# A change to a kernel

A Trainium2 kernel in raw Bass. Each change is traced through the code before it is run; then its result is given, and at the end why.

## The inputs

The reference program's inputs, by name, type and shape:

~~~text
x: float32 [8, 256, 512]
ctx_2048: float32 [8, 256, 512]
g_xattn: float32 [1]
g_ffn: float32 [1]
L0_xattn_Wq: float32 [256, 256]
L0_xattn_bq: float32 [256]
L0_xattn_Wk: float32 [256, 256]
L0_xattn_bk: float32 [256]
L0_xattn_Wv: float32 [256, 256]
L0_xattn_bv: float32 [256]
L0_xattn_Wo: float32 [256, 256]
L0_xattn_bo: float32 [256]
L0_ffn_gate_w: float32 [12, 512]
L0_ffn_w1: float32 [12, 320, 512]
L0_ffn_w2: float32 [12, 512, 320]
L0_ffn_w3: float32 [12, 320, 512]
~~~

## The kernel

This version passes the check below. Parts that the changes do not touch are left out, as marked.

~~~python
from contextlib import ExitStack
import concourse.bass as bass
from concourse import mybir
ALU = mybir.AluOpType
ACT = mybir.ActivationFunctionType
AX_X = mybir.AxisListType.X
F32 = mybir.dt.float32
F16 = mybir.dt.float16
I32 = mybir.dt.int32
U32 = mybir.dt.uint32
U16 = mybir.dt.uint16
P = 128
EPS = 1e-5
class At:
    def __init__(self, i, mul, add):
        self.i, self.mul, self.add = i, mul, add
    def value(self, k=1, c=0):
        if self.i is None:
            return k * self.add + c
        return self.i * (k * self.mul) + (k * self.add + c)
    def before(self, n):
        return At(self.i, self.mul, self.add - n)
def wait(eng, sem, at, k, c=0, alone=None):
    if at.i is None and k * at.add + c <= 0:
        return
    assert k * at.add + c > 0, "a wait against nothing in a loop's first round"
    value = at.value(k, c)
    if alone is not None and at.i is not None:
        value = eng.to_reg(value)
        eng.wait_ge(alone, 1)
    eng.wait_ge(sem, value)
class Signals:
    def __init__(self, sem):
# ... lines 34 to 53 left out
        self.on = sem("on")
# ... lines 55 to 61 left out
        self.top = sem("top")
        self.turned = sem("turned")
        self.shift = sem("shift")
        self.shst = sem("shst")
        self.shld = sem("shld")
def flamingo_kernel(nc, x, ctx_in, g_xattn, g_ffn, WqT, bq, WkT, bk, WvT, bv, WoT, bo, gateT, wall, out):
    B, C, T = x.shape
    H, DK = 16, C // 16
    CT, TT = C // P, T // P
    NE = gateT.shape[1]
    WCOL = wall.shape[2]
    FT = 3
    F = (WCOL - FT * T) // (2 * TT)
    assert -(-F // P) == FT
    FL = F - (FT - 1) * P
    TOP = 2
    TOK = B * C
    NT = TOK // P
    TILES = (TOP * TOK + NE * (P - 1)) // P
    SCALE = DK ** -0.5
    ZW = H * T // P
    G = H // 2
    SHIFT = 64.0
    PARTS = 3
    GROUPS, GH = H // 4, 4
    RING = 4
    UM = H * TT // 2
    Z_LEAST, Z_MOST = 1e-20, 1e30
    HOT = TOP * NT // 4
    LO = 2048.0
    TR = 4
    LAG = 2
    PIECES = 4
    EB = 4
    HB = 2 * (FT - 1) + 1
    assert 2 * FL == P
    W2 = TT * 2 * F
    WS, HS = 256.0, 16.0
    WQ = WCOL // 4
    q_dram = nc.dram_tensor("q_parts", [2, C, T], F16).ap()
    k_dram = nc.dram_tensor("k_parts", [2, C, T], F16).ap()
    z_dram = nc.dram_tensor("inverse_sums", [GH, GROUPS, T], F32).ap()
    shift_dram = nc.dram_tensor("shift_rows", [H, T], F16).ap()
    xn_dram = nc.dram_tensor("tokens_normed", [TOK, 2 * T], F16).ap()
    w_dram = nc.dram_tensor("weight_parts", [NE, P, 2, WCOL], F16).ap()
    x_v = x.rearrange("b (m p) t -> b p m t", p=P)
    c_v = ctx_in.rearrange("b (m p) t -> b p m t", p=P)
    out_v = out[0:TOK].rearrange("(b m p) t -> b p m t", b=B, p=P)
    top = ExitStack()
    with top:
        def sb(name, shape, dt=F32, stack=top):
            return stack.enter_context(nc.sbuf_tensor(name, shape, dt))
        def sem(name):
            return top.enter_context(nc.semaphore(name))
        res = sb("residual", [P, NT * T])
        ident = sb("ident", [P, P])
        ident16 = sb("ident16", [P, P], F16)
        ones = sb("ones", [P, P])
        below = sb("below", [P, P])
        gate = sb("gate", [P, TT, NE])
        lgT = sb("lgT", [NE, C])
        logits = sb("logits", [P, NT * NE])
        rows = sb("rows", [1, 2 * C + 2])
        cols = sb("cols", [P, 4 * CT + 5])
        ok = sb("ok", [P, ZW])
        ok_min = sb("ok_min", [P, 1])
        bad = sb("bad", [P, 1], U16)
        maxima = sb("maxima", [P, H * TT])
        shift_t = sb("shift_t", [H * TT, P], F16)
# ... lines 131 to 141 left out
        Q = [sb(f"Q{i}", [P, G, T], F16, att) for i in range(2)]
        K = [sb(f"K{i}", [P, G, T], F16, att) for i in range(2)]
        V = [sb(f"V{i}", [P, TT, H, 2 * DK], F32, att) for i in range(2)]
# ... lines 145 to 157 left out
        on = kf
# ... lines 159 to 175 left out
        W = sb("W", [P, EB * 2 * WCOL], F16)
# ... lines 177 to 186 left out
        upto_et = sb("upto_et", [P, NE * NT])
        prev_et = sb("prev_et", [P, NE * NT])
        tot_f = sb("tot_f", [P, NE])
        tot_i = sb("tot_i", [P, NE], I32)
        ntl_i = sb("ntl_i", [P, NE], I32)
        ntl = sb("ntl", [P, NE])
        endt = sb("endt", [P, NE])
        startt = sb("startt", [P, NE])
        slot_e = sb("slot_e", [P, NT, NE])
        slot_m = sb("slot_m", [P, TOP, NT, NE])
        slot_f = sb("slot_f", [P, TOP * NT])
        slot_i = sb("slot_i", [P, TOP * NT], I32)
        til_i = sb("til_i", [P, TOP * NT], I32)
        row_i = sb("row_i", [P, TOP * NT], I32)
        til_f = sb("til_f", [P, TOP * NT])
        row_f = sb("row_f", [P, TOP * NT])
        row_hot = sb("row_hot", [P, TOP * NT, P], F16)
        til_tok = sb("til_tok", [P, TOP * NT, 2, TILES], F16)
        til_w = sb("til_w", [P, TOP * NT, 2, TILES], F16)
        w_hi = sb("w_hi", [P, TOP * NT], F16)
        w_rest = sb("w_rest", [P, TOP * NT])
        w_lo = sb("w_lo", [P, TOP * NT], F16)
        slot_tok = sb("slot_tok", [P, TILES], U32)
        slot_out = sb("slot_out", [P, TILES], U32)
        slot_w = sb("slot_w", [P, TILES])
        slot_pad = sb("slot_pad", [P, TILES])
        spare = sb("spare", [P, 2])
        le = sb("le", [P, TILES, NE])
        et_f = sb("et_f", [P, TILES])
        table = sb("table", [P, TILES + NE], U16)
        xg = [sb(f"xg{i}", [P, 2 * T], F16) for i in range(TR)]
        xT = [sb(f"xT{i}", [P, 2 * TT, P], F16) for i in range(2)]
        act1 = [sb(f"act1_{i}", [P, F]) for i in range(2)]
        hh = [sb(f"hh{i}", [P, F]) for i in range(2)]
        hs = [sb(f"hs{i}", [P, 2 * F], F16) for i in range(2)]
        hT = [sb(f"hT{i}", [P, HB, P], F16) for i in range(2)]
        yo = [sb(f"yo{i}", [P, T]) for i in range(TR)]
        S = [top.enter_context(nc.psum_tensor(f"S{i}", [P, 2 * T], F32)) for i in range(2)]
        O = [top.enter_context(nc.psum_tensor(f"O{i}", [P, T], F32)) for i in range(2)]
        MA = top.enter_context(nc.psum_tensor("MA", [P, T], F32))
        MC = top.enter_context(nc.psum_tensor("MC", [P, T], F32))
        h1_ps, h3_ps = S[0][:, 0:F], S[0][:, T:T + F]
        xt_ps, ht_ps = S[1][:, 0:T].bitcast(F16), S[1][:, T:2 * T].bitcast(F16)
        y_ps = O[0]
        bq_c, bk_c, bo_c = (cols[:, n * CT:(n + 1) * CT] for n in range(3))
        bog_c = cols[:, 3 * CT:4 * CT]
        tg_c = cols[:, 4 * CT:4 * CT + 2]
        tgs_c = cols[:, 4 * CT + 4:4 * CT + 5]
        bv_r = rows[:, 0:C]
        g_r = rows[:, 2 * C:2 * C + 2]
        fast = Signals(lambda name: sem("f_" + name))
        slow = Signals(lambda name: sem("g_" + name))
        s_okall = sem("s_okall")
        s_oksum = sem("s_oksum")
        s_bad = sem("s_bad")
        s_rows = [sem(f"s_rows{i}") for i in range(2)]
        s_done = sem("s_done")
        def both_runs(eng, attention):
            attention(eng, fast, False)
            eng.wait_ge(s_bad, 1)
            with eng.If(eng.value_load(bad[0:1, 0:1], min_val=0, max_val=1) > 0):
                attention(eng, slow, True)
        NCONST2 = 3 + 3 + 1
# ... lines 250 to 263 left out
        A_USES = {n: k for k, n in enumerate(("k0", "k1", "q0", "q1", "v0", "v1"))}
        C_USES = {n: k for k, n in enumerate(("o0", "o1", "t0", "t1", "lg", "lt"))}
        NA, NCU = len(A_USES), len(C_USES)
        EXTRA = {3: "k0", 4: "k1", 5: "q0", 7: "q1", 8: "o0", 9: "v0", 10: "o1", 11: "v1", 12: "t0", 13: "t1",
                 14: "lg", 15: "lt"}
        ON_AT, XN2_AT, SPLIT_AT = 6, 11, 6
        OZ = 16 * 4 * GH
        VS = GROUPS * TT
        def quarters(t):
            if t.i is None and t.add == 0:
                steps, experts = (4, 8, 11, 12), (0,)
            elif t.i is None and t.add == 1:
                steps, experts = (0, 2, 4, 6, 8, 10, 12, 14), (1, 2)
            elif t.i is None and t.add == B:
                steps, experts = (0, 2, 4, 6, 8, 10, 12, 13), (NE - 3, NE - 2)
            elif t.i is None and t.add == B + 1:
                steps, experts = (7, 7), (NE - 1,)
            else:
                steps, experts = (0, 5, 9, 12), (t.before(-1),)
            experts = [e if isinstance(e, At) else At(None, 0, e) for e in experts]
            return [(v, experts[n // 4], n % 4) for n, v in enumerate(steps)]
        def slots(eng, slot):
            slot(eng, At(None, 0, 0), 0, True, False, False)
            slot(eng, At(None, 0, 1), 1, True, True, False)
            with eng.Fori(0, (B - 2) // 2) as i:
                slot(eng, At(i, 2, 2), 0, True, True, True)
                slot(eng, At(i, 2, 3), 1, True, True, True)
            slot(eng, At(None, 0, B), 0, False, True, True)
            slot(eng, At(None, 0, B + 1), 1, False, False, True)
# ... lines 293 to 296 left out
        s_tok = sem("s_tok")
        s_table = sem("s_table")
        s_wr = sem("s_wr")
        s_wf = [sem(f"s_wf{i}") for i in range(2)]
        s_whi, s_wlo = sem("s_whi"), sem("s_wlo")
        s_wst = [sem(f"s_wst{i}") for i in range(2)]
        s_hi = sem("s_hi")
        s_lo = sem("s_lo")
        s_xg = [sem(f"s_xg{i}") for i in range(TR)]
        s_xt = sem("s_xt")
        s_xT = sem("s_xT")
        s_h1 = sem("s_h1")
        s_h = sem("s_h")
        s_silu = sem("s_silu")
        s_hh = sem("s_hh")
        s_ht = sem("s_ht")
        s_hT = sem("s_hT")
        s_y = sem("s_y")
        s_yo = sem("s_yo")
        def tiles(eng, step):
            first = TR - 1
            rounds = (TILES - first - 1) // TR
            for n in range(first):
                step(eng, At(None, 0, n), n)
            with eng.Fori(0, rounds) as i:
                for n in range(first, first + TR):
                    step(eng, At(i, TR, n), n)
            for n in range(first + rounds * TR, TILES):
                step(eng, At(None, 0, n), n)
        def load_expert(eng, e):
            flat = w_dram[e].rearrange("p h n -> p (h n)")
            step = 2 * WCOL // PIECES
            for n in range(PIECES):
                at = (e % EB) * 2 * WCOL + n * step
                eng.dma_start(W[:, at:at + step], flat[:, n * step:(n + 1) * step]).then_inc(s_wr, 16)
        s_add = sem("s_add")
        s_landed = sem("s_landed")
        s_stored = sem("s_stored")
        s_spare = sem("s_spare")
        ranks, hots = [0], []
        block = top.enter_context(nc.Block())
        @block.sync
        def _(sp):
            sp.dma_start(w4[:, 0, :, :], WkT.rearrange("(k p) n -> p k n", p=P)).then_inc(s_const, 16)
            def attention(sp, g, guard):
                sp.sem_inc(g.oz, 16)
                sp.sem_inc(g.xnst, 16)
                def load_batch(b, par):
                    sp.dma_start(ctx_sb[par][:, :, :],
                                 c_v[bass.ds(b.value(), 1)].rearrange("b p m t -> p (b m) t")).then_inc(g.xc, 16)
                    sp.dma_start(res[:, bass.ds(b.value(CT * T), CT * T)].rearrange("p (m t) -> p m t", m=CT),
                                 x_v[bass.ds(b.value(), 1)].rearrange("b p m t -> p (b m) t")).then_inc(g.xc, 16)
                def slot(sp, t, par, a, b_, c):
                    if b_ and guard:
                        bb = t.before(1)
                        wait(sp, g.shld, bb, 32, 0, s_bog)
                        wait(sp, g.shift, bb, 1, 1, s_bog)
                        sp.dma_start(shift_dram.rearrange("h (n p) -> (h n) p", p=P), shift_t[:, :])\
                            .then_inc(g.shst, 16)
                        wait(sp, g.shst, bb, 16, 16, s_bog)
                        for s in range(2):
                            row = 64 * s + PARTS * DK
                            sp.dma_start(Q[1 - par][row:row + 1, :, :],
                                         shift_dram.rearrange("(a g s) t -> s a g t", s=2, a=1)[s]).then_inc(g.shld, 16)
                    if a:
                        wait(sp, g.xc, t, 32, 0, s_bog)
# ... lines 363 to 411 left out
            both_runs(sp, attention)
            sp.sem_inc(s_stored, 1)
            sp.wait_ge(s_pool_c, 5)
            for n in range(TT):
# ... lines 416 to 418 left out
            for e in range(EB // 2, NE):
                if e == EB:
                    sp.wait_ge(s_table, 2)
                if e >= EB:
                    end = sp.value_load(table[0:1, TILES + e - EB:TILES + e - EB + 1], min_val=1,
                                        max_val=TILES + 1)
                    sp.wait_ge(s_y, end)
                if e == NE - 1:
                    for n in range(2):
                        sp.wait_ge(s_wst[n], 16 * 2 * NE)
                sp.wait_ge(s_wr, 16 * PIECES * e)
                load_expert(sp, e)
            sp.wait_ge(s_wr, 16 * PIECES * NE)
        @block.gpsimd
        def _(pool):
# ... lines 434 to 453 left out
                def lo_part(b, parts, f, hi, lo):
                    wait(pool, hi, b, 1, 1)
                    pool.tensor_tensor(parts[:, 1], f[:, :, :], parts[:, 0], ALU.subtract).then_inc(lo, 1)
                def slot(pool, t, par, a, b_, c):
                    if a:
                        pool.wait_ge(s_pool_c, 5)
                        lo_part(t, cs, ctx_sb[par], g.ch, g.cl)
                        wait(pool, g.mv, t, CT, CT, s_pool_c)
                        pool.tensor_scalar(veps[:, :], mv[:, :, 1], EPS, None, ALU.add).then_inc(g.veps, 1)
                        wait(pool, g.veps, t, 1, 1)
                        pool.tensor_tensor(rstd[:, :], veps[:, :], neg_half[:, :], ALU.pow).then_inc(g.rstd, 1)
                        lo_part(t, xs, xn, g.xh, g.xl)
                        lo_part(t, ks, kf, g.kh, g.kl)
                    if c:
                        lo_part(t.before(2), os_, on, g.oh, g.ol)
                    if a:
                        lo_part(t, qs, qf, g.qh, g.ql)
                    if c:
                        bc = t.before(2)
                        wait(pool, g.mv2, bc, CT, CT, s_pool_c)
                        pool.tensor_scalar(veps2[:, :], mv2[:, :, 1], EPS, None, ALU.add).then_inc(g.veps2, 1)
                        wait(pool, g.veps2, bc, 1, 1)
                        pool.tensor_tensor(rstd2[:, :], veps2[:, :], neg_half[:, :], ALU.pow).then_inc(g.rstd2, 1)
                        wait(pool, g.x2h, bc, 1, 1)
                        pool.tensor_tensor(xs2[:, 1], xn2[:, :, :], xs2[:, 0], ALU.subtract).then_inc(g.x2l, 1)
                slots(pool, slot)
            both_runs(pool, attention)
            pool.wait_ge(s_hot, 1)
            for n, values in enumerate((w_hi, w_lo)):
                pool.tensor_tensor(til_w[:, :, n, :], til_tok[:, :, 0, :],
                                   values[:, :].unsqueeze(2).to_broadcast([P, TOP * NT, TILES]), ALU.mult)\
                    .then_inc(s_tilw, 1)
            pool.sem_inc(s_landed, TR)
            pool.wait_ge(s_tok, 1)
            def gather(j):
                if j >= TR:
                    pool.wait_ge(s_xt, j - TR + 1)
                pool.indirect_dma_start(out=xg[j % TR][:, :], out_offset=None, in_=xn_dram[:, :],
                                        in_offset=bass.IndirectOffsetOnAxis(ap=slot_tok[:, j:j + 1], axis=0))\
                    .then_inc(s_xg[j % TR], 16)
            def add(j):
                pool.wait_ge(s_yo, j + 1)
                if j >= 1:
                    pool.wait_ge(s_add, 16 * j)
                    pool.sem_inc(s_landed, 1)
                pool.indirect_dma_start(out=out[:, :],
                                        out_offset=bass.IndirectOffsetOnAxis(ap=slot_out[:, j:j + 1], axis=0),
                                        in_=yo[j % TR][:, :], in_offset=None, compute_op=ALU.add)\
                    .then_inc(s_add, 16)
            for j in range(TR):
                gather(j)
            pool.wait_ge(s_tok, 2)
            pool.wait_ge(s_spare, 16 * TT)
            pool.wait_ge(s_stored, 1)
            for j in range(TILES + LAG):
                if j + TR < TILES:
                    gather(j + TR)
                if j >= LAG:
                    add(j - LAG)
            pool.wait_ge(s_add, 16 * TILES)
        @block.scalar
        def _(act):
            act.dma_start(bv_r, bv.rearrange("(a n) -> a n", a=1)).then_inc(s_rowc, 16)
            for n, g_ in enumerate((g_xattn, g_ffn)):
                act.dma_start(g_r[:, n:n + 1], g_.rearrange("(a n) -> a n", a=1)).then_inc(s_rowc, 16)
            for dst, src in ((bq_c, bq), (bk_c, bk), (bo_c, bo)):
                act.dma_start(dst, src).then_inc(s_const2, 16)
            for n, src in enumerate((WqT, WvT, WoT)):
                act.dma_start(w4[:, n + 1, :, :], src.rearrange("(k p) n -> p k n", p=P)).then_inc(s_const2, 16)
            act.dma_start(gate[:, :, :], gateT.rearrange("(k p) n -> p k n", p=P)).then_inc(s_const2, 16)
            act.wait_ge(s_bias, 2)
            act.activation(tg_c, cols[:, 4 * CT + 2:4 * CT + 4], ACT.Tanh).then_inc(s_tanh, 1)
            def shift_rows(stacks, factor):
                for r0 in (64 * s + 32 for s in range(2)):
                    act.activation(stacks[0][r0:r0 + 32, :, :].rearrange("p g t -> p (g t)"),
                                   ones[r0:r0 + 32, 0:1].to_broadcast([32, G * T]), ACT.Copy, scale=factor)\
                        .then_inc(s_rows[0], 1)
            def load_quarter(e, c):
                act.dma_start(wf[c % 2][:, :], wall[bass.ds(e.value(), 1), :, c * WQ:(c + 1) * WQ]
                              .rearrange("e p n -> p (e n)")).then_inc(s_wf[c % 2], 16)
            def store_quarter(e, c):
                wait(act, s_wlo, e, 4, c + 1, s_bias)
                act.dma_start(w_dram[bass.ds(e.value(), 1), :, :, c * WQ:(c + 1) * WQ]
                              .rearrange("e p h n -> p (e h) n"), wp[c % 2][:, :, :]).then_inc(s_wst[c % 2], 16)
                e, c = (e, c + 2) if c < 2 else (e.before(-1), c - 2)
                if e.i is not None or e.add < NE:
                    load_quarter(e, c)
            def attention(act, g, guard):
                if not guard:
                    act.wait_ge(g.xc, 32)
# ... lines 544 to 547 left out
                def slot(act, t, par, a, b_, c):
                    splits = [] if guard else quarters(t)
                    if not b_:
                        for _, e, c in splits:
# ... lines 552 to 554 left out
                    for u in range(2 * VS):
# ... lines 556 to 558 left out
                        for v, e, c in splits:
                            if u == 2 * min(v + 2, VS - 1) + 1:
                                store_quarter(e, c)
                slots(act, slot)
# ... lines 563 to 567 left out
            for e in range(EB // 2):
                if e >= 1:
                    act.wait_ge(s_wr, 16 * PIECES * e)
                load_expert(act, e)
            act.wait_ge(s_wexp, 1)
            act.activation(el[:, :], dl[:, :], ACT.Exp).then_inc(s_wexp, 1)
            act.activation(warm[:, :], ones[:, 0:1], ACT.Silu)
            def gate_tile(act, j, n):
                wait(act, s_h1, j, 1, 1)
                if n >= 2:
                    wait(act, s_hh, j, 1, -1)
                act.activation(act1[n % 2][:, :], h1_ps, ACT.Silu, scale=1.0 / WS).then_inc(s_silu, 1)
            def hi_part(act, j, n):
                wait(act, s_hh, j, 1, 1)
                if n >= 2:
                    wait(act, s_ht, j, 1, -1)
                act.activation(hs[n % 2][:, 0:F], hh[n % 2][:, :], ACT.Copy).then_inc(s_hi, 1)
            def weigh(act, j, n):
                wait(act, s_y, j, 1, 2)
                wait(act, s_landed, j, 1, 1)
                act.activation(yo[n % TR][:, :], y_ps[:, :], ACT.Copy, scale=slot_w[:, bass.ds(j.value(), 1)])\
                    .then_inc(s_yo, 1)
            def step(act, j, n):
                gate_tile(act, j, n)
                hi_part(act, j, n)
                if n >= 1:
                    weigh(act, j.before(1), n - 1)
                if j.i is None and 1 <= j.add <= 2:
                    store_quarter(At(None, 0, NE - 1), j.add + 1)
# ... lines 597 to 600 left out
        def _(dve):
            def split_projections(ns):
                for n in ns:
                    dve.tensor_scalar(w4s[:, 0, n], w4[:, n], WS, None, ALU.mult).then_inc(s_w4, 1)
                    dve.wait_ge(s_w4, 2 * n + 1)
                    dve.scalar_tensor_tensor(out=w4s[:, 1, n], in0=w4[:, n], scalar=WS, in1=w4s[:, 0, n],
                                             op0=ALU.mult, op1=ALU.subtract).then_inc(s_w4, 1)
            dve.wait_ge(s_const, 16)
            split_projections((0,))
# ... lines 610 to 613 left out
            def done(ins):
                steps[0] += 1
                ins.then_inc(s_r, 1)
                return steps[0]
            def then(n):
                dve.wait_ge(s_r, n)
            def best(sem_best, n0, n1):
                for n in range(n0, n1):
                    dve.max(top8[:, n, :], logits[:, n * NE:(n + 1) * NE]).then_inc(sem_best, 1)
                dve.wait_ge(sem_best, n1 - n0)
                for n in range(n0, n1):
                    dve.max_index(idx8[:, n, :], top8[:, n, :], logits[:, n * NE:(n + 1) * NE]).then_inc(sem_best, 1)
                dve.wait_ge(sem_best, 2 * (n1 - n0))
            def split_quarter(e, c):
                wait(dve, s_wf[c % 2], e, 16 * 2, 16 * (c // 2 + 1), s_tanh)
                wait(dve, s_wst[c % 2], e, 16 * 2, 16 * (c // 2), s_tanh)
                dve.tensor_scalar(wp[c % 2][:, 0], wf[c % 2][:, :], WS, None, ALU.mult).then_inc(s_whi, 1)
                wait(dve, s_whi, e, 4, c + 1)
                dve.scalar_tensor_tensor(out=wp[c % 2][:, 1], in0=wf[c % 2][:, :], scalar=WS,
                                         in1=wp[c % 2][:, 0], op0=ALU.mult, op1=ALU.subtract).then_inc(s_wlo, 1)
            def attention(dve, g, guard):
                dve.sem_inc(g.c_free, 1)
# ... lines 636 to 639 left out
                def rest(b, m, n=1):
                    return res[:, bass.ds(b.value(CT * T, m * T), n * T)]
                def slot(dve, t, par, a, b_, c):
                    bb, bc = t.before(1), t.before(2)
                    if b_ and guard:
                        wait(dve, g.turned, bb, 1)
                        for u in range(UM):
                            wait(dve, g.raw, bb, UM, u + 1)
                            dve.tensor_reduce(maxima[:, 2 * u:2 * u + 2],
                                              S[u % 2][:, :].rearrange("p (n t) -> p n t", n=2), AX_X, ALU.max)\
                                .then_inc(g.top, 1)
                        wait(dve, g.turned, bb, 1, 1)
                        wait(dve, g.shst, bb, 16)
                        dve.tensor_scalar(shift_t[:, :], O[0][0:H * TT, 0:P], -1.0 / SHIFT, None, ALU.mult)\
# ... lines 654 to 662 left out
                    if c:
                        wait(dve, g.zl, bc, 16, 16)
                        if not guard:
                            for n, (bound, op) in enumerate(((Z_LEAST, ALU.is_ge), (Z_MOST, ALU.is_le))):
                                wait(dve, g.ok, bc, 2, 1 + n)
                                dve.scalar_tensor_tensor(out=ok[:, :], in0=zl[:, :], scalar=bound,
                                                         in1=ok[:, :], op0=op, op1=ALU.mult).then_inc(g.ok, 1)
                        dve.reciprocal(zr[:, :], zl[:, :]).then_inc(g.rz, 1)
                        if not (a or b_) and not guard:
                            dve.wait_ge(g.ok, 2 * B + 1)
                            dve.tensor_reduce(ok_min[:, :], ok[:, :], AX_X, ALU.min).then_inc(s_okall, 1)
                            dve.wait_ge(s_oksum, 1)
                            dve.tensor_scalar(bad[:, :], MC[:, 0:1], P - 0.5, None, ALU.is_lt).then_inc(s_bad, 1)
# ... lines 676 to 687 left out
                    for v in range(VS):
# ... lines 689 to 693 left out
                        if t.i is None and t.add == 0 and not guard and v == SPLIT_AT:
                            split_projections((2, 3))
                            dve.wait_ge(s_tanh, 1)
                            dve.tensor_scalar(bog_c, bo_c, tg_c[:, 0:1], None, ALU.mult).then_inc(s_bog, 1)
                            dve.tensor_scalar(tgs_c, tg_c[:, 0:1], 1.0 / WS, None, ALU.mult).then_inc(s_bog, 1)
                            dve.wait_ge(s_bog, 2)
                        if t.i is None and t.add == 0 and not guard and v == 2:
                            dve.wait_ge(s_const2, 16 * NCONST2)
                            split_projections((1,))
                        if a and v == 2:
                            wait(dve, g.rstd, t, 1, 1)
                            wait(dve, g.xl, t, 1)
                            for m in range(CT):
                                dve.tensor_scalar(xn[:, m, :], rest(t, m), mv[:, m, 0:1], rstd[:, m:m + 1],
                                                  ALU.subtract, ALU.mult).then_inc(g.xn, 1)
                            wait(dve, g.xn, t, CT, CT)
                            dve.tensor_copy(xs[:, 0], xn[:, :, :]).then_inc(g.xh, 1)
                        if c and v == ON_AT:
                            wait(dve, g.oz, bc, OZ, OZ + 16)
                            wait(dve, g.ol, bc, 1, 1)
                            if a:
                                wait(dve, g.kl, t, 1, 1)
                            dve.tensor_tensor(on[:, :, :], oc[:, :, :], zc[:, :, :], ALU.mult).then_inc(g.on, 1)
                            wait(dve, g.on, bc, 1, 2)
                            dve.tensor_copy(os_[:, 0], on[:, :, :]).then_inc(g.oh, 1)
# ... lines 719 to 743 left out
                        if c and what in C_USES:
                            wait(dve, g.c_full, bc, NCU, C_USES[what] + 1)
                            if what[0] == "o":
                                m = int(what[1])
                                wait(dve, g.xb, bc, CT, m + 1)
                                dve.scalar_tensor_tensor(out=rest(bc, m), in0=MC[:, :], scalar=tgs_c,
                                                         in1=rest(bc, m), op0=ALU.mult, op1=ALU.add).then_inc(g.c_free, 1)
                            elif what[0] == "t":
                                dve.tensor_copy(xT2[:, int(what[1]), :], MC[:, :]).then_inc(g.c_free, 1)
# ... lines 753 to 764 left out
                        if c and v == XN2_AT:
                            wait(dve, g.rstd2, bc, 1, 1)
                            wait(dve, g.xnst, bc, 16, 16)
                            for m in range(CT):
                                dve.tensor_scalar(xn2[:, m, :], rest(bc, m), mv2[:, m, 0:1], rstd2[:, m:m + 1],
                                                  ALU.subtract, ALU.mult).then_inc(g.xn2, 1)
                            wait(dve, g.xn2, bc, CT, CT)
                            dve.tensor_copy(xs2[:, 0], xn2[:, :, :]).then_inc(g.x2h, 1)
# ... lines 773 to 783 left out
            both_runs(dve, attention)
            dve.sem_inc(s_done, 1)
            dve.wait_ge(s_done, 2)
            best(s_best, NT - CT, NT)
            dve.tensor_tensor(dl[:, :], top8[:, :, 1], top8[:, :, 0], ALU.subtract).then_inc(s_wexp, 1)
            last = done(dve.tensor_copy(idxf[:, :, :], idx8[:, :, 0:TOP].rearrange("p n k -> p k n")))
            then(last)
            dve.wait_ge(s_num, 6)
            e_row = iota_f[:, 0:NE].unsqueeze(1).to_broadcast([P, NT, NE])
            for k in range(TOP):
                last = done(dve.tensor_tensor(onehot[:, k], e_row, idxf[:, k].unsqueeze(2).to_broadcast([P, NT, NE]),
                                              ALU.is_equal))
            then(last)
            ranks[0] = done(dve.tensor_tensor(picks[:, :, :], onehot[:, 0], onehot[:, 1], ALU.add))
            dve.wait_ge(s_wexp, 2)
            last = done(dve.tensor_scalar(el1[:, :], el[:, :], 1.0, None, ALU.add))
            then(last)
            last = done(dve.reciprocal(cw[:, 0], el1[:, :]))
            then(last)
            last = done(dve.tensor_tensor(cw[:, 1], cw[:, 0], el[:, :], ALU.mult))
            then(last)
            last = done(dve.tensor_scalar(cwg[:, :, :], cw[:, :, :], tg_c[:, 1:2], None, ALU.mult))
            then(last)
            last = done(dve.tensor_copy(w_hi[:, :], cwg[:, :, :].rearrange("p k n -> p (k n)")))
            then(last)
            last = done(dve.tensor_tensor(w_rest[:, :], cwg[:, :, :].rearrange("p k n -> p (k n)"), w_hi[:, :],
                                          ALU.subtract))
            then(last)
            last = done(dve.tensor_scalar(w_lo[:, :], w_rest[:, :], LO, None, ALU.mult))
            for n, sign in enumerate((-1.0, 1.0)):
                last = done(dve.tensor_scalar(spare[:, n:n + 1], tok_f[:, 0:1], float(TOK), sign, ALU.add, ALU.mult))
            dve.wait_ge(s_rank, 1)
            last = done(dve.tensor_copy(count_et[:, :].rearrange("p (e n) -> p e n", e=NE),
                                        MC[:, 0:NT * NE].rearrange("p (n e) -> p e n", e=NE)))
            then(last)
            last = done(dve.tensor_tensor_scan(upto_et[:, :], keep_et[:, :], count_et[:, :], 0.0, ALU.mult, ALU.add))
            then(last)
            last = done(dve.tensor_tensor(prev_et[:, :], upto_et[:, :], count_et[:, :], ALU.subtract))
            last = done(dve.tensor_scalar(tot_f[:, :], upto_et[:, NT - 1::NT], float(P - 1), None, ALU.add))
            then(last)
            last = done(dve.tensor_copy(tot_i[:, :], tot_f[:, :]))
            then(last)
            last = done(dve.tensor_scalar(ntl_i[:, :], tot_i[:, :], 7, None, ALU.logical_shift_right))
            then(last)
            last = done(dve.tensor_copy(ntl[:, :], ntl_i[:, :]))
            then(last)
            last = done(dve.tensor_tensor_scan(endt[:, :], ones[:, 0:NE], ntl[:, :], 0.0, ALU.mult, ALU.add))
            then(last)
            last = done(dve.tensor_tensor(startt[:, :], endt[:, :], ntl[:, :], ALU.subtract))
            then(last)
            last = done(dve.scalar_tensor_tensor(
                out=prev_et[:, :].rearrange("p (e n) -> p e n", e=NE),
                in0=startt[:, :].unsqueeze(2).to_broadcast([P, NE, NT]), scalar=float(P),
                in1=prev_et[:, :].rearrange("p (e n) -> p e n", e=NE), op0=ALU.mult, op1=ALU.add))
            then(last)
            last = done(dve.tensor_tensor(slot_e[:, :, :], MA[:, 0:NT * NE].rearrange("p (n e) -> p n e", e=NE),
                                          prev_et[:, :].rearrange("p (e n) -> p n e", e=NE), ALU.add))
            then(last)
            for k in range(TOP):
                last = done(dve.tensor_tensor(slot_m[:, k], onehot[:, k], slot_e[:, :, :], ALU.mult))
            then(last)
            last = done(dve.tensor_reduce(slot_f[:, :], slot_m[:, :, :, :].rearrange("p k n e -> p (k n) e"), AX_X,
                                          ALU.add))
            then(last)
            last = done(dve.tensor_copy(slot_i[:, :], slot_f[:, :]))
            then(last)
            last = done(dve.tensor_scalar(til_i[:, :], slot_i[:, :], 7, None, ALU.logical_shift_right))
            last = done(dve.tensor_scalar(row_i[:, :], slot_i[:, :], P - 1, None, ALU.bitwise_and))
            then(last)
            last = done(dve.tensor_copy(til_f[:, :], til_i[:, :]))
            last = done(dve.tensor_copy(row_f[:, :], row_i[:, :]))
            then(last)
            PAIRS = TOP * NT
            last = done(dve.tensor_tensor(til_tok[:, :, 0, :], iota_f[:, 0:TILES].unsqueeze(1).to_broadcast([P, PAIRS, TILES]),
                                          til_f[:, :].unsqueeze(2).to_broadcast([P, PAIRS, TILES]), ALU.is_equal))
            then(last)
            dve.sem_inc(s_hot, 1)
            last = done(dve.tensor_tensor(til_tok[:, :, 1, :], til_tok[:, :, 0, :],
                                          tok_f[:, :].unsqueeze(2).to_broadcast([P, PAIRS, TILES]), ALU.mult))
            for n in range(0, PAIRS, HOT):
                hots.append(done(dve.tensor_tensor(
                    row_hot[:, n:n + HOT, :], iota_f[:, :].unsqueeze(1).to_broadcast([P, HOT, P]),
                    row_f[:, n:n + HOT].unsqueeze(2).to_broadcast([P, HOT, P]), ALU.is_equal)))
            dve.wait_ge(s_tab, 1)
            tab = MC[:, 0:2 * TILES].rearrange("p (k n) -> p k n", k=2)
            dve.tensor_copy(slot_tok[:, :], tab[:, 1]).then_inc(s_tok, 1)
            last = done(dve.tensor_scalar(slot_pad[:, :], tab[:, 0], spare[:, 0:1], spare[:, 1:2], ALU.mult, ALU.add))
            then(last)
            dve.tensor_tensor(slot_out[:, :], tab[:, 1], slot_pad[:, :], ALU.add).then_inc(s_tok, 1)
            last = done(dve.tensor_tensor(le[:, :, :], endt[:, :].unsqueeze(1).to_broadcast([P, TILES, NE]),
                                          iota_f[:, 0:TILES].unsqueeze(2).to_broadcast([P, TILES, NE]), ALU.is_le))
            then(last)
            last = done(dve.tensor_reduce(et_f[:, :], le[:, :, :], AX_X, ALU.add))
            then(last)
            last = done(dve.tensor_scalar(et_f[:, :], et_f[:, :], float(NE - 1), None, ALU.min))
            then(last)
            dve.tensor_scalar(table[:, TILES:TILES + NE], endt[:, :], 1.0, None, ALU.add).then_inc(s_table, 1)
            dve.tensor_scalar(table[:, 0:TILES], et_f[:, :], 1.0, 16.0 * PIECES, ALU.add, ALU.mult).then_inc(s_table, 1)
            dve.wait_ge(s_tab, 2)
            last = done(dve.tensor_scalar(slot_w[:, :], MA[:, TILES:2 * TILES], 1.0 / (LO * WS * HS), None, ALU.mult))
            then(last)
            dve.scalar_tensor_tensor(out=slot_w[:, :], in0=MA[:, 0:TILES], scalar=1.0 / (WS * HS), in1=slot_w[:, :],
                                     op0=ALU.mult, op1=ALU.add).then_inc(s_tok, 1)
            def x_out(dve, j, n):
                wait(dve, s_xt, j, 1, 1)
                if n >= 2:
                    wait(dve, s_h, j, 1, -1)
                dve.tensor_copy(xT[n % 2][:, :, :], xt_ps.rearrange("p (k n) -> p k n", n=P)).then_inc(s_xT, 1)
            def step(dve, j, n):
                par = n % 2
                wait(dve, s_silu, j, 1, 1)
                if n >= 1:
                    wait(dve, s_ht, j, 1, -1)
                wait(dve, s_h, j, 1, 1)
                dve.scalar_tensor_tensor(out=hh[par][:, :], in0=h3_ps, scalar=HS / WS, in1=act1[par][:, :],
                                         op0=ALU.mult, op1=ALU.mult).then_inc(s_hh, 1)
                if n < TILES - 1:
                    x_out(dve, At(j.i, j.mul, j.add + 1), n + 1)
                wait(dve, s_hi, j, 1, 1)
                dve.tensor_tensor(hs[par][:, F:F + FL], hh[par][:, F - FL:F], hs[par][:, F - FL:F], ALU.subtract)
                dve.tensor_tensor(hs[par][:, F + FL:2 * F], hh[par][:, 0:F - FL], hs[par][:, 0:F - FL], ALU.subtract)\
                    .then_inc(s_lo, 1)
                wait(dve, s_ht, j, 1, 1)
                if n >= 2:
                    wait(dve, s_y, j, 1)
                dve.tensor_copy(hT[par][:, :, :], ht_ps[:, 0:HB * P].rearrange("p (k n) -> p k n", n=P))\
                    .then_inc(s_hT, 1)
                if j.i is None and j.add < 2:
                    split_quarter(At(None, 0, NE - 1), j.add + 2)
            x_out(dve, At(None, 0, 0), 0)
            tiles(dve, step)
        @block.tensor
        def _(pe):
            pe.wait_ge(s_rowc, 16 * 3)
# ... lines 918 to 921 left out
            def attention(pe, g, guard):
# ... lines 923 to 935 left out
                def row_maxima(b, par):
# ... lines 937 to 949 left out
                    wait(pe, g.os, b, GROUPS, 0, s_bias)
                    pe.transpose(O[0][0:H * TT, 0:P], maxima[:, :], ident[:, :]).then_inc(g.turned, 1)
                    wait(pe, g.shld, b, 32, 32)
                def values(b, par, v):
# ... lines 954 to 966 left out
                PASSES = ((0, 0), (1, 0), (0, 1))
                def project(t, par, what):
# ... lines 969 to 972 left out
                    if what[0] == "v":
                        for i in range(2):
                            st = 2 * m + i
                            for n, (wp_, xp) in enumerate(PASSES):
                                for k in range(CT):
                                    last = pe.matmul(MA[:, i * C:(i + 1) * C], cs[:, xp, k, st * P:(st + 1) * P],
                                                     w4s[:, wp_, 2, k, :], start=(n == 0 and k == 0),
                                                     stop=(n == len(PASSES) - 1 and k == CT - 1))
                    else:
                        w, src, hi, lo = (1, xs, g.xh, g.xl) if what[0] == "q" else (0, cs, g.ch, g.cl)
                        last = three(MA, w, m, src, t, hi, lo, m == 0, 1)
                    last.then_inc(g.a_full, 1)
                def three(bank, w, m, src, b, hi, lo, first, c):
                    for n, (wp_, xp) in enumerate(PASSES):
                        if first and n == 0:
                            if w == 3 and b.i is not None:
                                pe.wait_ge(s_w4, 8)
                            wait(pe, hi, b, 1, 1)
                        if first and xp == 1:
                            wait(pe, lo, b, 1, c)
                        for k in range(CT):
                            last = pe.matmul(bank[:, :], w4s[:, wp_, w, k, m * P:(m + 1) * P], src[:, xp, k, :],
                                             start=(n == 0 and k == 0), stop=(n == len(PASSES) - 1 and k == CT - 1))
                    return last
                def output(b, what):
                    wait(pe, g.c_free, b, NCU, C_USES[what] + 1, s_bias if what == "lt" else None)
                    if what[0] == "o":
                        m = int(what[1])
# ... lines 1001 to 1058 left out
            last.then_inc(s_tab, 1)
            pe.wait_ge(s_table, 2)
            pe.sem_inc(s_y, 1)
            def turn_x(j, n):
                pe.wait_ge(s_xg[n % TR], At(j.i, j.mul // TR, j.add // TR).value(16, 16))
                wait(pe, s_xT, j, 1)
                for k in range(2 * TT):
                    last = pe.transpose(xt_ps[:, k * P:(k + 1) * P], xg[n % TR][:, k * P:(k + 1) * P], ident16[:, :])
                last.then_inc(s_xt, 1)
            def weights_of(j):
                one = 16 * PIECES
                landed = pe.value_load(table[0:1, bass.ds(j.value(), 1)], min_val=one, max_val=one * NE)
                return landed, ((landed - one) & (one * (EB - 1))) * (2 * WCOL // one)
            def hidden(j, par, off):
                for n, (ps, full) in enumerate(((h1_ps, s_h1), (h3_ps, s_h))):
                    for k in range(TT):
                        for xp, w in ((0, 0), (0, 1), (1, 0)):
                            last = pe.matmul(ps, xT[par][:, xp * TT + k, :],
                                             W[:, bass.ds(off + (w * WCOL + (2 * k + n) * F), F)],
                                             start=(k == 0 and (xp, w) == (0, 0)),
                                             stop=(k == TT - 1 and (xp, w) == (1, 0)))
                    last.then_inc(full, 1)
            def turn_h(j, par):
                wait(pe, s_lo, j, 1, 1)
                wait(pe, s_hT, j, 1)
                for k in range(HB):
                    c = (F + FL if k % 2 else 0) + k // 2 * P if k < HB - 1 else F - FL
                    last = pe.transpose(ht_ps[:, k * P:(k + 1) * P], hs[par][:, c:c + P], ident16[:, :])
                last.then_inc(s_ht, 1)
            def down(j, par, off):
                wait(pe, s_hT, j, 1, 1)
                wait(pe, s_yo, j, 1)
                products = [(2 * k + hp, P, k, w) for k in range(FT - 1) for hp, w in ((0, 0), (0, 1), (1, 0))]
                products += [(HB - 1, FL, FT - 1, 1), (HB - 1, P, FT - 1, 0)]
                for n, (block, rows_, k, w) in enumerate(products):
                    last = pe.matmul(y_ps[:, :], hT[par][0:rows_, block, :],
                                     W[0:rows_, bass.ds(off + (w * WCOL + W2 + k * T), T)],
                                     start=(n == 0), stop=(n == len(products) - 1))
                last.then_inc(s_y, 1)
# ... lines 1098 to 1114 left out
def kernel(**inputs):
# ... lines 1116 to 1120 left out
    NE, F, T = w1.shape
    FT = -(-F // P)
# ... lines 1123 to 1139 left out
    args = [nc.dram_tensor(k, v.shape, mybir.dt.from_np(v.dtype), kind="ExternalInput").ap()
            for k, v in arrays.items()]
    B, C, T = a["x"].shape
    out = nc.dram_tensor("out", [B * C + P, T], F32, kind="ExternalOutput").ap()
# ... lines 1144 to 1147 left out
~~~

## The check

Each version is built for the chip and then run in the instruction-level simulator with its race detector on. The run must end, and the outputs must be finite and agree with the reference within bounds. A version can fail by a data race, a semaphore race, a deadlock, NaN or inf, wrong values, a read of memory that it has not written, or a refusal by the build. The simulator fills memory that was never written with NaN and refuses most reads of bytes that still belong to an earlier tile.

## Change 1, to the kernel above

~~~diff
--- before.py
+++ after.py
@@ -91,6 +91,7 @@
     LO = 2048.0
     TR = 4
     LAG = 2
+    DEEP = 3
     PIECES = 4
     EB = 4
     HB = 2 * (FT - 1) + 1
@@ -214,6 +215,10 @@
         le = sb("le", [P, TILES, NE])
         et_f = sb("et_f", [P, TILES])
         table = sb("table", [P, TILES + NE], U16)
+        et_c = sb("et_c", [P, TILES])
+        turned = sb("turned", [P, 2, TILES])
+        unused = sb("unused", [P, TILES])
+        turns = sb("turns", [P, TILES], U16)
         xg = [sb(f"xg{i}", [P, 2 * T], F16) for i in range(TR)]
         xT = [sb(f"xT{i}", [P, 2 * TT, P], F16) for i in range(2)]
         act1 = [sb(f"act1_{i}", [P, F]) for i in range(2)]
@@ -329,7 +334,8 @@
             for n in range(PIECES):
                 at = (e % EB) * 2 * WCOL + n * step
                 eng.dma_start(W[:, at:at + step], flat[:, n * step:(n + 1) * step]).then_inc(s_wr, 16)
-        s_add = sem("s_add")
+        s_add = [sem(f"s_add{i}") for i in range(TR)]
+        s_turns = sem("s_turns")
         s_landed = sem("s_landed")
         s_stored = sem("s_stored")
         s_spare = sem("s_spare")
@@ -492,25 +498,38 @@
                                         in_offset=bass.IndirectOffsetOnAxis(ap=slot_tok[:, j:j + 1], axis=0))\
                     .then_inc(s_xg[j % TR], 16)
             def add(j):
-                pool.wait_ge(s_yo, j + 1)
-                if j >= 1:
-                    pool.wait_ge(s_add, 16 * j)
+                if j >= DEEP:
+                    pool.wait_ge(s_add[(j - DEEP) % TR], 16 * ((j - DEEP) // TR + 1))
                     pool.sem_inc(s_landed, 1)
+                if 1 <= j < TR + DEEP - 1:
+                    pool.wait_ge(s_yo, j + 1)
+                    pool.wait_ge(s_add[(j - 1) % TR], 16 * ((j - 1) // TR + 1))
+                elif j >= 1:
+                    turn = pool.value_load(turns[0:1, j:j + 1], min_val=0, max_val=3)
+                    behind1 = pool.to_reg((turn & 1) * 16 + 16 * ((j - 1) // TR))
+                    behind2 = pool.to_reg((turn & 2) * 8 + 16 * ((j - 2) // TR))
+                    pool.wait_ge(s_yo, j + 1)
+                    pool.wait_ge(s_add[(j - 1) % TR], behind1)
+                    pool.wait_ge(s_add[(j - 2) % TR], behind2)
+                else:
+                    pool.wait_ge(s_yo, 1)
                 pool.indirect_dma_start(out=out[:, :],
                                         out_offset=bass.IndirectOffsetOnAxis(ap=slot_out[:, j:j + 1], axis=0),
                                         in_=yo[j % TR][:, :], in_offset=None, compute_op=ALU.add)\
-                    .then_inc(s_add, 16)
+                    .then_inc(s_add[j % TR], 16)
             for j in range(TR):
                 gather(j)
             pool.wait_ge(s_tok, 2)
             pool.wait_ge(s_spare, 16 * TT)
             pool.wait_ge(s_stored, 1)
+            pool.wait_ge(s_turns, 1)
             for j in range(TILES + LAG):
                 if j + TR < TILES:
                     gather(j + TR)
                 if j >= LAG:
                     add(j - LAG)
-            pool.wait_ge(s_add, 16 * TILES)
+            for n in range(TR):
+                pool.wait_ge(s_add[n], 16 * len(range(n, TILES, TR)))
         @block.scalar
         def _(act):
             act.dma_start(bv_r, bv.rearrange("(a n) -> a n", a=1)).then_inc(s_rowc, 16)
@@ -875,15 +894,25 @@
             then(last)
             last = done(dve.tensor_reduce(et_f[:, :], le[:, :, :], AX_X, ALU.add))
             then(last)
-            last = done(dve.tensor_scalar(et_f[:, :], et_f[:, :], float(NE - 1), None, ALU.min))
+            last = done(dve.tensor_scalar(et_c[:, :], et_f[:, :], float(NE - 1), None, ALU.min))
             then(last)
             dve.tensor_scalar(table[:, TILES:TILES + NE], endt[:, :], 1.0, None, ALU.add).then_inc(s_table, 1)
-            dve.tensor_scalar(table[:, 0:TILES], et_f[:, :], 1.0, 16.0 * PIECES, ALU.add, ALU.mult).then_inc(s_table, 1)
+            dve.tensor_scalar(table[:, 0:TILES], et_c[:, :], 1.0, 16.0 * PIECES, ALU.add, ALU.mult).then_inc(s_table, 1)
             dve.wait_ge(s_tab, 2)
             last = done(dve.tensor_scalar(slot_w[:, :], MA[:, TILES:2 * TILES], 1.0 / (LO * WS * HS), None, ALU.mult))
             then(last)
             dve.scalar_tensor_tensor(out=slot_w[:, :], in0=MA[:, 0:TILES], scalar=1.0 / (WS * HS), in1=slot_w[:, :],
                                      op0=ALU.mult, op1=ALU.add).then_inc(s_tok, 1)
+            last = done(dve.tensor_scalar(unused[:, :], et_f[:, :], NE - 0.5, None, ALU.is_gt))
+            for n in range(2):
+                last = done(dve.tensor_tensor(turned[:, n, 2:TILES], et_f[:, 2:TILES], et_f[:, 1 - n:TILES - 1 - n],
+                                              ALU.is_gt))
+            then(last)
+            for n in range(2):
+                last = done(dve.tensor_tensor(turned[:, n, 2:TILES], turned[:, n, 2:TILES], unused[:, 2:TILES], ALU.max))
+            then(last)
+            dve.scalar_tensor_tensor(out=turns[:, 2:TILES], in0=turned[:, 1, 2:TILES], scalar=2.0,
+                                     in1=turned[:, 0, 2:TILES], op0=ALU.mult, op1=ALU.add).then_inc(s_turns, 1)
             def x_out(dve, j, n):
                 wait(dve, s_xt, j, 1, 1)
                 if n >= 2:
~~~

### Trace

**Step 1, inventory.**
- `DEEP = 3` is a new constant.
- New SBUF tiles are `et_c`, `turned`, `unused` (F32) and `turns` (U16), with TILES columns each (`turned` has two rows of them), allocated before `xg`.
- `s_add` becomes four semaphores, one per `yo` slot, and `s_turns` is new.
- `add(j)` on the pool queue: the full wait on add j-1 becomes a full wait on j-3, plus conditional waits on j-1 and j-2. `s_landed` is now raised for j-3.
- The pool waits for `s_turns` before its main loop, and the closing wait is split over four semaphores.
- Vector: the clamp writes `et_c` instead of `et_f`, `table` reads `et_c`, and six new instructions build `turns`.

**Step 2, the rename of the clamp.** `et_f` is written by `tensor_reduce(et_f[:, :], le...)`, followed by `then(last)`. The clamp writes all of `et_c`, again followed by `then(last)`. The new `table[:, 0:TILES]` reads `et_c`, so its values are as before. `et_f` stays unclamped: NE marks a tile beyond the last expert. Nothing printed reads the old clamped `et_f` anywhere else.

**Step 3, slices and order of the new vector work.** `unused` is `et_f > NE - 0.5`, 1 exactly for et_f = NE. For n = 0 the compare is `et_f[2:TILES]` against `et_f[1:TILES-1]`, lag 1. For n = 1 it is against `et_f[0:TILES-2]`, lag 2. All have TILES-2 columns.

Does any read run ahead of its write? The Trainium skill's Vector engine page states that same-engine read-after-write is not made safe by the per-op DRAIN and that a semaphore removes the stale read. The first `then(last)` waits for the full `s_r` count, which covers `unused` and both rows of `turned`. The second covers both maxima. Only then does the last op read. `then(last)` closes it.

`turns` = 2·row1 + row0, an integer 0 to 3, exact in U16 and within `min_val=0, max_val=3`. Columns 0 and 1 are never written; the first `value_load` is at j = TR+DEEP-1 = 6. The pool waits on `s_turns` before the loop, so column 6 onward is written. Operands are SBUF tiles with at most two tensor inputs, all starting at partition 0, which is legal and avoids the quadrant hazard.

The extra `done` calls raise `s_r` after the `hots` numbers were taken, so PE waits at or below those numbers keep their meaning.

**Step 4, add(j) by hand.** TR = 4.
- j = 0: waits `s_yo` 1, issues on s_add[0].
- j = 1: waits s_add[0] ≥ 16.
- j = 3: waits s_add[0] ≥ 16 (add 0), raises `s_landed`, then waits s_add[2] ≥ 16.
- j = 5: DEEP wait on add 2, then s_add[0] ≥ 16·(4//4+1) = 32, so add 4 has landed.
- j = 6: DEEP wait on add 3, s_add[3] ≥ 16. behind1 concerns add 5, sem 1: 16 + 16·bit0. behind2 concerns add 4, sem 0: 16 + 16·bit1. With the bit set the value is 32, full landing; clear, it is 16, already met by add 1 or add 0.
- j = 10: DEEP add 7, sem 3 ≥ 32; behind1 add 9, sem 1: 32 + 16·bit0; behind2 add 8, sem 0: 32 + 16·bit1.

`(turn & 2) * 8` yields 16, and no wait value is zero. The last waits are 16 times each slot's number of adds, which is the final total.

**Step 5, can one semaphore hold two adds in flight?** The Trainium skill's DMA page warns that two DMAs sharing a semaphore can fill each other's count. Adds j and j+4 share one. Add j+3 waits for add j in full before anything later issues, so add j+4 starts from a settled count. A clear-bit wait is already satisfied while add j-1 is in flight, and nothing is inferred from that. Each slot's semaphore therefore has one unsettled DMA at most.

**Step 6, do overlapping adds touch the same rows?** The same page says an accumulate beside another access of the same bytes loses data. Add j can overlap j-1 or j-2 only with bits clear. `et_f` counts ends at or below the tile, so it never decreases; a clear bit means the same expert, and not an unused tile. A token enters an expert once, because its two choices are different experts, so real rows differ.

And the pads? A pad slot has both tab values zero, so `slot_out` becomes the `spare[:, 1:2]` value, tok_f + TOK, presumably one row per partition. Two tiles with pads would hit the same spare rows. `startt` and the ranks fill an expert's slots in order, so only its last tile has pads. The next expert's tile sees its bits set for both j-1 and j-2, and j-3 is always landed. Unused tiles are all pads, and `unused` forces both bits. No two pad tiles overlap.

**Step 7, `yo` reuse.** `weigh(m)` waits `s_landed` ≥ m+1 and writes yo[m%4], last read by add m-4. `s_landed` starts at TR = 4 and add j raises it to 4 + (j-2). The value m+1 comes at j = m-1, right after the wait for add (m-1)-3 = m-4. For m = 4, add 3 brings 5 after add 0 landed. The count and the buffer agree.

**Step 8, a cycle?** The raise now comes later: weigh(m) needs add(m-1) begun, after `gather(m+5)`, which waits `s_xt` ≥ m+2, that is turn_x(m+1). Does that need weigh(m)? On the scalar queue weigh(m) stands behind hi_part(m+1), which waits for hh of tile m+1, hence hidden(m+1), hence turn_x(m+1). So turn_x(m+1) already had to precede weigh(m), whatever the left-out PE step order. Add(m-2) needs weigh(m-2), which is earlier in scalar order, and the raise in add(m-1) precedes its own `s_yo` wait. No cycle closes.

`pool.wait_ge(s_turns, 1)` sits after the first four gathers. The vector code before it needs only `s_tab` and earlier signals, and PE's `s_tab` work is not fed by the pool's main loop. At the tail, weigh(TILES-1) needs add(TILES-2), in iteration TILES with no gather left.

**Step 9, registers, names, space.** The pool code is unrolled, with one `value_load` and two `to_reg` per add from j = 6. Both calls, and `&` on a loaded value, occur elsewhere (`weights_of`, `wait`). How registers are recycled over that many trips is not shown. The semaphore named `turned` carries an f_ or g_ prefix, unlike the tile. Space grows by four F32 rows and one U16 row of TILES columns; the total cannot be formed.

**Step 10, weighing.** Nothing found fails. The riskiest new access is two accumulating scatters into `out` in flight together; it is closed by the two `ALU.is_gt` compares with the `unused` maximum, plus the DEEP wait. Residual risks are register supply in the unrolled pool stream and a detector that treats an indirect destination as the whole tensor. The forecast is a pass.

Verdict before the run: it passes the check (chance of passing: 77 in 100).

### Result

The version passed the check. It also gave the right result on a Trainium2 chip.

## Why change 1 passed

A near version failed with a semaphore race:

~~~text
SemaphoreRace: Pool (I-1189) waits for semaphore $247 s_add >= 16, which can be met by Pool (I-1174) (incremented it to 16) and also by Pool (I-1182) (incremented it to 32): on hardware the wait may pass after either.
~~~

From that version to this one (the hunks that bear on the fault; 5 others are left out):

~~~diff
--- before.py
+++ after.py
@@ -92,4 +92,5 @@
     TR = 4
     LAG = 2
+    DEEP = 3
     PIECES = 4
     EB = 4
@@ -330,5 +335,6 @@
                 at = (e % EB) * 2 * WCOL + n * step
                 eng.dma_start(W[:, at:at + step], flat[:, n * step:(n + 1) * step]).then_inc(s_wr, 16)
-        s_add = sem("s_add")
+        s_add = [sem(f"s_add{i}") for i in range(TR)]
+        s_turns = sem("s_turns")
         s_landed = sem("s_landed")
         s_stored = sem("s_stored")
@@ -493,12 +499,23 @@
                     .then_inc(s_xg[j % TR], 16)
             def add(j):
-                pool.wait_ge(s_yo, j + 1)
-                if j >= 2:
-                    pool.wait_ge(s_add, 16 * (j - 1))
+                if j >= DEEP:
+                    pool.wait_ge(s_add[(j - DEEP) % TR], 16 * ((j - DEEP) // TR + 1))
                     pool.sem_inc(s_landed, 1)
+                if 1 <= j < TR + DEEP - 1:
+                    pool.wait_ge(s_yo, j + 1)
+                    pool.wait_ge(s_add[(j - 1) % TR], 16 * ((j - 1) // TR + 1))
+                elif j >= 1:
+                    turn = pool.value_load(turns[0:1, j:j + 1], min_val=0, max_val=3)
+                    behind1 = pool.to_reg((turn & 1) * 16 + 16 * ((j - 1) // TR))
+                    behind2 = pool.to_reg((turn & 2) * 8 + 16 * ((j - 2) // TR))
+                    pool.wait_ge(s_yo, j + 1)
+                    pool.wait_ge(s_add[(j - 1) % TR], behind1)
+                    pool.wait_ge(s_add[(j - 2) % TR], behind2)
+                else:
+                    pool.wait_ge(s_yo, 1)
                 pool.indirect_dma_start(out=out[:, :],
                                         out_offset=bass.IndirectOffsetOnAxis(ap=slot_out[:, j:j + 1], axis=0),
                                         in_=yo[j % TR][:, :], in_offset=None, compute_op=ALU.add)\
-                    .then_inc(s_add, 16)
+                    .then_inc(s_add[j % TR], 16)
             for j in range(TR):
                 gather(j)
@@ -511,5 +529,6 @@
                 if j >= LAG:
                     add(j - LAG)
-            pool.wait_ge(s_add, 16 * TILES)
+            for n in range(TR):
+                pool.wait_ge(s_add[n], 16 * len(range(n, TILES, TR)))
         @block.scalar
         def _(act):
~~~

Up to three accumulating scatters are now in flight, which breaks most easily where a count stands for a particular add. The near version kept one `s_add` and waited `pool.wait_ge(s_add, 16 * (j - 1))`. At add 2 that asks for 16 with adds 0 and 1 both issued. The message says I-1189's wait for 16 can be met by I-1174 or I-1182; likely these are adds 0 and 1. The Trainium skill's DMA page gives the same rule: two DMAs in flight on one semaphore can fill each other's count, and only the full increment means landed.

Here `.then_inc(s_add[j % TR], 16)` separates them. Add j+4 reuses add j's semaphore, but add j+3 first waits for add j through `s_add[(j - DEEP) % TR]`, so each semaphore has at most one unsettled add. The old kernel shared one semaphore safely because `16 * j` settled every earlier add first.

The data needs its own order. The near version let neighbouring adds overlap whatever rows they named; its message does not report that hazard. Here adds 1 to 5 wait fully for the previous one. Later, `behind1` and `behind2` demand full landing when the expert changed or the tile is unused; same-expert tiles may overlap because their rows differ.

The trace in hindsight. Steps 4 and 5 decide it: at j = 6 the waits are `s_add[3]` at 16, `s_add[1]` at 16 or 32 and `s_add[0]` at 16 or 32, and no semaphore has two unsettled adds. Step 6 closes the row overlap, though the spare-row layout was put as "presumably" and the rank order comes from left-out lines. Step 8 did not need the left-out PE step order for its main argument. The pass settles, for this build, the register supply of step 9 and the detector doubt of step 10. The correct chip result is a separate run that agrees; it does not prove every data-dependent overlap.

To carry over. When a chain of accumulating DMAs is allowed to overlap, check, for each wait on a semaphore's count, that every increment it does not count is ordered after the wait or after the increments it counts. Then check separately that every pair left unordered names different rows, padding rows included.
